# A change to a kernel

A Trainium2 kernel in Tile. Each change is traced through the code before it is run; then its result is given, and at the end why.

## The inputs

From the reference program:

~~~python
kernel_name = 'mk_metaformer_d1_conv_nchw256_00edd8'
~~~

The reference program's inputs, by name, type and shape:

~~~text
x: float32 [4, 256, 32, 32]
L0_conv_norm_w: float32 [256]
L0_conv_norm_b: float32 [256]
L0_conv_skip_scale: float32 [1]
L0_conv_m_inw: float32 [4, 256, 64]
L0_conv_m_convw: float32 [4, 128, 4]
L0_conv_m_convb: float32 [4, 128]
L0_conv_m_xpw: float32 [4, 36, 128]
L0_conv_m_dtw: float32 [4, 128, 4]
L0_conv_m_dtb: float32 [4, 128]
L0_conv_m_alog: float32 [4, 128, 16]
L0_conv_m_d: float32 [4, 128]
L0_conv_m_outw: float32 [4, 64, 128]
L0_conv_qdw_w: float32 [4, 64, 3]
L0_conv_qdw_b: float32 [4]
L0_conv_qpw_w: float32 [4, 4, 1]
L0_conv_qpw_b: float32 [4]
L0_conv_rdw_w: float32 [256, 1, 3]
L0_conv_rdw_b: float32 [256]
L0_conv_rpw_w: float32 [256, 256, 1]
L0_conv_rpw_b: float32 [256]
L0_conv_fdw_w: float32 [512, 1, 3]
L0_conv_fdw_b: float32 [512]
L0_conv_fpw_w: float32 [256, 512, 1]
L0_conv_fpw_b: float32 [256]
L0_conv_lc_w: float32 [256, 1, 3]
L0_conv_lc_b: float32 [256]
L0_conv_attn_inw: float32 [768, 256]
L0_conv_attn_inb: float32 [768]
L0_conv_attn_outw: float32 [256, 256]
L0_conv_attn_outb: float32 [256]
L0_conv_lgn_w: float32 [256]
L0_conv_lgn_b: float32 [256]
L0_conv_fc_w: float32 [256, 512]
L0_conv_fc_b: float32 [256]
L0_conv_dwc_w: float32 [256, 1, 3, 3]
L0_conv_dwc_b: float32 [256]
L0_conv_proj_w: float32 [256, 256]
L0_conv_proj_b: float32 [256]
L0_ffn_Wg: float32 [256, 8]
L0_ffn_bg: float32 [8]
L0_ffn_W1: float32 [8, 256, 1024]
L0_ffn_b1: float32 [8, 1024]
L0_ffn_W2: float32 [8, 1024, 256]
L0_ffn_b2: float32 [8, 256]
~~~

## The kernel

This version passes the check below. Parts that the changes do not touch are left out, as marked.

~~~python
from contextlib import ExitStack
import concourse.bass as bass
import concourse.tile as tile
from concourse import mybir
from concourse.bass import ds, ts
from concourse.masks import make_identity
from concourse._compat import with_exitstack
F32 = mybir.dt.float32
AF = mybir.ActivationFunctionType
ALU = mybir.AluOpType
AX = mybir.AxisListType
P = 128
C = 256
NC2 = C // P
HH = WW = 32
N = HH * WW
HALF = 512
NB, DM, DIN, DS, DTR, KC = 4, 64, 128, 16, 4, 4
NHEAD, HD = 8, 32
NE, DFF = 8, 1024
NHC = DFF // P
LEFT = KC - 1
_VECS = [
# ... lines 24 to 29 left out
_AT = {}
# ... lines 31 to 34 left out
NCOL = _ncol
SPAN, INVERSE, ADDED = 1e18, 1e12, 1e-19
LATE, LATEST = 4, 3
LOG_EXP = "natural_log_exp_and_others"
@with_exitstack
def kernel_body(ctx: ExitStack, tc: tile.TileContext, *args):
    nc = tc.nc
    B = args[0].shape[0]
    fpool = ctx.enter_context(tc.tile_pool(name="flag", bufs=1))
    sums = fpool.tile([P, 2, B * 4], F32, name="sums")
    bad = fpool.tile([1, 1], mybir.dt.int32, name="bad")
    network(tc, *args, sums=sums, bad=bad)
    again = nc.values_load(
        bad[0:1, 0:1], min_val=0, max_val=1, skip_runtime_bounds_check_because="0 or 1"
    )
    with tc.If(again > 0):
        network(tc, *args)
# ... lines 52 to 79 left out
):
    nc = tc.nc
    shifted = sums is None
    B = x.shape[0]
    cpool = ctx.enter_context(tc.tile_pool(name="consts", bufs=1))
    psum = ctx.enter_context(tc.tile_pool(name="psum", bufs=8, space=bass.MemoryType.PSUM))
    def ps_tile(name):
        return psum.tile([P, HALF], F32, tag="ps", name=name)
    dram = ctx.enter_context(tc.tile_pool(name="x1_dram", bufs=1, space=bass.MemoryType.DRAM))
    XL = [dram.tile([P, NC2, N], F32, name=f"XL_{b}") for b in range(B)]
    V = cpool.tile([P, NCOL], F32, name="V")
    nc.scalar.dma_start(V, vecs)
    def col(name, i=0, rows=slice(0, P)):
        at = _AT[name] + i
        return V[rows, at : at + 1]
    ident = cpool.tile([P, P], F32, name="ident")
    make_identity(nc, ident)
    ones_mean = cpool.tile([P, P], F32, name="ones_mean")
    nc.gpsimd.memset(ones_mean, 1.0 / C)
    eps6 = cpool.tile([P, 1], F32, name="eps6")
    nc.gpsimd.memset(eps6, 1e-6)
    eps5 = cpool.tile([P, 1], F32, name="eps5")
    nc.gpsimd.memset(eps5, 1e-5)
    eps11 = cpool.tile([P, 1], F32, name="eps11")
    nc.gpsimd.memset(eps11, 1e-11)
    added = cpool.tile([P, 1], F32, name="added")
    nc.gpsimd.memset(added, ADDED)
    one = cpool.tile([P, 1], F32, name="one")
# ... lines 108 to 112 left out
    with tc.tile_pool(name="w_conv", bufs=1) as wp, tc.tile_pool(
        name="act8", bufs=8
    ) as act8, tc.tile_pool(name="act4", bufs=7) as act4, tc.tile_pool(
        name="act2", bufs=17
    ) as act2, tc.tile_pool(name="steps", bufs=2) as actd, tc.tile_pool(
        name="steps4", bufs=6
    ) as acts, tc.tile_pool(name="rows", bufs=3) as actc, tc.tile_pool(
        name="small", bufs=1
    ) as small, tc.tile_pool(
        name="spread", bufs=2, space=bass.MemoryType.DRAM
    ) as spread:
        XN = {}
        def place_xn(b):
            xn = XN[b] = act8.tile([P, NC2, N + LEFT], F32, tag="a8", name=f"xn_{b}")
            nc.gpsimd.memset(xn[:, :, 0:LEFT], 0.0)
            for c in range(NC2):
                nc.sync.dma_start(xn[:, c, LEFT:], x[b, ts(c, P), :])
        place_xn(0)
        later = []
        def load(ap, name, eng=None):
            t = wp.tile(list(ap.shape), F32, name=name)
            if eng is None:
                later.append((t, ap))
            else:
                eng.dma_start(t, ap)
            return t
# ... lines 139 to 144 left out
        qdwT_s = wp.tile([P, NC2 * 3 * NB + 32 - NB], F32, name="qdwT_s")
        qpwT_s = wp.tile([P, C], F32, name="qpwT_s")
        qdw_b = wp.tile([P, 1], F32, name="qdw_b")
# ... lines 148 to 150 left out
        wqkT_s = wp.tile([P, NC2, 4, P], F32, name="wqkT_s")
        qk_b = wp.tile([P, 4], F32, name="qk_b")
        vb = wp.tile([P, NC2], F32, name="vb")
        ob = wp.tile([P, NC2], F32, name="ob")
        prb = wp.tile([P, NC2], F32, name="prb")
        fcm = wp.tile([P, 2 * NC2, 1], F32, name="fcm")
        fcb = wp.tile([P, NC2], F32, name="fcb")
# ... lines 158 to 232 left out
        GD, GS = DIN // 32, DS // 4
        states = [ts(i, 32) for i in range(4)]
        quads = wp.tile([P, 32], F32, name="quads")
        nc.vector.tensor_reduce(quads, ident.rearrange("p (s g) -> p g s", s=4), AX.X, ALU.add)
        A = wp.tile([P, GD, NB, GS], F32, name="A")
        inwk = wp.tile([P, NC2, KC, DIN], F32, name="inwk")
        wdt = wp.tile([P, NB, DIN], F32, name="wdt")
        al = act4.tile([P, GD, NB * DS], F32, tag="a4", name="al")
# ... lines 241 to 243 left out
        dtw_s = act4.tile([DTR, NB, DIN], F32, tag="a4", name="dtw_s")
        nc.scalar.dma_start(dtw_s, dtwT)
        def weights():
            for n in range(NB):
# ... lines 248 to 254 left out
                )
                taps = ps(f"taps_{n}")
                nc.tensor.matmul(
                    taps, ones, diag.rearrange("p k d -> p (k d)"), start=True, stop=True
# ... lines 259 to 266 left out
            for n in range(NB):
                xp = ps(f"xpw_{n}")
                nc.tensor.transpose(xp[0:DTR, 0:P], xpwT_s[:, n, 0:DTR], ident)
                xpw = a2(f"xpw_s_{n}", DTR)
                nc.scalar.copy(xpw[:, 0:P], xp[0:DTR, 0:P])
                yield 1
                wd = ps(f"wd_{n}")
                nc.tensor.matmul(wd[:, 0:P], xpw[:, 0:P], dtw_s[:, n, :], start=True, stop=True)
                nc.scalar.copy(wdt[:, n, :], wd[:, 0:P])
# ... lines 276 to 285 left out
        def ps(name):
            return psum.tile([P, HALF], F32, tag="ps", name=name)
        def a8(name):
            return act8.tile([P, NC2, N], F32, tag="a8", name=name)
        def a8_padded(name):
            t = act8.tile([P, NC2, N + 2], F32, tag="a8", name=name)
            nc.gpsimd.memset(t[:, :, 0:1], 0.0)
            nc.gpsimd.memset(t[:, :, N + 1 : N + 2], 0.0)
            return t
        def a4(name):
            return act4.tile([P, N], F32, tag="a4", name=name)
        def a2(name, rows=P):
            return act2.tile([rows, HALF], F32, tag="a2", name=name)
        def half(h):
            return ts(h, HALF)
        loaded = [None]
        def log_exp():
            if loaded[0] != LOG_EXP:
                nc.scalar.preload_act_table_set(LOG_EXP)
                loaded[0] = LOG_EXP
        def root(r, var, eps, scale=1.0):
            log_exp()
            nc.scalar.activation(r, var, AF.Ln, bias=eps, scale=scale)
            nc.scalar.activation(r, r, AF.Exp, scale=-0.5)
        def product(name, w, co, chunks):
            out = ps(name)
            for ci, chunk in enumerate(chunks):
                nc.tensor.matmul(
                    out, w[:, ci, ts(co, P)], chunk, start=(ci == 0), stop=(ci == len(chunks) - 1)
                )
            return out
        def column_mean(name, chunks):
            out = ps(name)
            for ci, chunk in enumerate(chunks):
                nc.tensor.matmul(
                    out, ones_mean, chunk, start=(ci == 0), stop=(ci == len(chunks) - 1)
                )
            return out
        def in_turn(items, make, use, lag=2, every=1):
            made, lag = [], lag // every
            for at in range(len(items) + lag):
                if at >= lag:
                    use(items[at - lag], made[at - lag])
                if at < len(items):
                    made.append(make(items[at]))
                yield every
        CO_H = [(co, h) for co in range(NC2) for h in range(2)]
        def depthwise3(dst, c, src, c_src, w, wi, bias):
            nc.scalar.activation(
                dst[:, c, :], src[:, c_src, 0:N], AF.Identity, bias=bias, scale=col(w, 3 * wi)
            )
            yield 1
            for k in (1, 2):
                nc.vector.scalar_tensor_tensor(
                    dst[:, c, :], src[:, c_src, k : k + N], col(w, 3 * wi + k), dst[:, c, :],
                    ALU.mult, ALU.add,
                )
                yield 1
        def edge(d):
            return slice(max(0, -d), HH - max(0, d)), slice(max(0, d), HH - max(0, -d))
        XM = {}
        def first_normalised():
            xn = XN[0]
            def part(c, h):
                return xn[:, c, ds(LEFT + h * HALF, HALF)]
# ... lines 351 to 377 left out
            def part(c, h):
                return xn[:, c, ds(LEFT + h * HALF, HALF)]
            yield 4
            def centre(h, mean):
                for c in range(NC2):
                    nc.vector.tensor_tensor(part(c, h), part(c, h), mean, ALU.subtract)
# ... lines 384 to 411 left out
        T = {}
        LEAD = 3
        NSTEP = GS * GD
        def where(n):
            return n // 2, slice((n % 2) * DM, (n % 2) * DM + DM)
        def project_u(b, n, h):
            c, rows = where(n)
            up = T[b, n, h, "up"] = ps(f"up_{b}_{n}_{h}")
            for k in range(KC):
                nc.tensor.matmul(
                    up, inwk[rows, c, k, :], XN[b][rows, c, ds(k + h * HALF, HALF)],
                    start=(k == 0), stop=(k == KC - 1),
                )
        def project_z(b, n, h):
            c, rows = where(n)
            zp = T[b, n, h, "zp"] = ps(f"zp_{b}_{n}_{h}")
            nc.tensor.matmul(
                zp, inwT_s[rows, c, ts(1, DIN)], XN[b][rows, c, ds(LEFT + h * HALF, HALF)],
                start=True, stop=True,
            )
        def copy_z(b, n, h):
            if h == 0:
                T[b, n, "z"] = a4(f"z_{b}_{n}")
            nc.scalar.copy(T[b, n, "z"][:, half(h)], T[b, n, h, "zp"])
        def silu(b, n):
            u = T[b, n, "u"] = a4(f"u_{b}_{n}")
            for h in range(2):
                nc.scalar.activation(
                    u[:, half(h)], T[b, n, h, "up"], AF.Silu, bias=col("convb", n)
                )
            for at in T.pop("z", []) + [(b, n, "z")]:
                nc.scalar.activation(T[at], T[at], AF.Silu)
            loaded[0] = None
            log_exp()
        def project_dt(b, n, h):
            dtp = T[b, n, h, "dtp"] = ps(f"dtp_{b}_{n}_{h}")
            nc.tensor.matmul(
                dtp, wdt[:, n, :], T[b, n, "u"][:, half(h)], start=True, stop=True
            )
        def softplus(b, n, h):
            dtp = T[b, n, h, "dtp"]
            low = T[b, n, h, "low"] = a2(f"low_{b}_{n}_{h}")
            over = T[b, n, h, "over"] = a2(f"over_{b}_{n}_{h}")
            nc.scalar.activation(low, dtp, AF.Abs, bias=col("dtb", n))
            nc.scalar.activation(over, dtp, AF.Relu, bias=col("dtb", n))
            nc.scalar.activation(low, low, AF.Exp, scale=-1.0)
            nc.scalar.activation(low, low, AF.Ln, bias=one)
        def sum_dt(b, n, h, eng=nc.gpsimd):
            both = T[b, n, h, "dt"] = actd.tile([P, 2, HALF], F32, tag="dt", name=f"dt_{b}_{n}_{h}")
            eng.tensor_tensor(both[:, 0, :], T[b, n, h, "low"], T[b, n, h, "over"], ALU.add)
        def times_u(b, n, h, eng=nc.gpsimd):
            both = T[b, n, h, "dt"]
            eng.tensor_tensor(
                both[:, 1, :], both[:, 0, :], T[b, n, "u"][:, half(h)], ALU.mult
            )
        def spread_dt(b, n, h, g):
            t = T[b, n, h, "dts", g] = acts.tile(
                [P, 2, HALF], F32, tag="dts", name=f"dts_{b}_{n}_{h}_{g}"
            )
            for r in states:
                nc.sync.dma_start(t[r], T[b, n, h, "dt"][ts(g, 32)])
        def project_c(b, n, h):
            cp = T[b, n, h, "cp"] = ps(f"cp_{b}_{n}_{h}")
            nc.tensor.matmul(
                cp[0:DS], xpwT_s[:, n, DTR + DS :], T[b, n, "u"][:, half(h)], start=True, stop=True
            )
        def copy_c(b, n, h):
            c_rows = a2(f"c_{b}_{n}_{h}", DS)
            nc.scalar.copy(c_rows, T[b, n, h, "cp"][0:DS])
            cd = T[b, n, h, "cd"] = spread.tile([DS, HALF], F32, tag="cd", name=f"cd_{b}_{n}_{h}")
            nc.sync.dma_start(cd, c_rows)
        def spread_c(b, n, h, q):
            t = T[b, n, h, "cs", q] = actc.tile([P, HALF], F32, tag="cs", name=f"cs_{b}_{n}_{h}_{q}")
            for i, r in enumerate(states):
                s = 4 * q + i
                nc.sync.dma_start(t[r], T[b, n, h, "cd"][s : s + 1, :].to_broadcast([32, HALF]))
        def spread_b(b, n, h, q):
            bs = T[b, n, h, "bs", q] = ps(f"bs_{b}_{n}_{h}_{q}")
            for i, r in enumerate(states):
                s = DTR + 4 * q + i
                nc.tensor.matmul(
                    bs[r], xpwT_s[:, n, s : s + 1].to_broadcast([P, 32]),
                    T[b, n, "u"][:, half(h)], start=True, stop=True,
                )
        def decay(b, n, h, i):
            q, g = divmod(i, GD)
            dA = T[b, n, h, "dA", i] = a2(f"dA_{b}_{n}_{h}_{i}")
            nc.scalar.activation(
                dA, T[b, n, h, "dts", g][:, 0, :], AF.Exp, scale=A[:, g, n, q : q + 1]
            )
        def step(b, n, h, i):
            q, g = divmod(i, GD)
            dBu = ps(f"dBu_{b}_{n}_{h}_{i}")
            nc.vector.tensor_tensor(
                dBu, T[b, n, h, "dts", g][:, 1, :], T[b, n, h, "bs", q], ALU.mult
            )
            hs = T[b, n, h, "hs", i] = a2(f"hs_{b}_{n}_{h}_{i}")
            if h == 0 and i == 0:
                T[b, n, "last"] = small.tile([P, NSTEP], F32, tag="last", name=f"last_{b}_{n}", bufs=2)
            last = T[b, n, "last"][:, i : i + 1]
            nc.vector.tensor_tensor_scan(
                hs, T[b, n, h, "dA", i], dBu, 0.0 if h == 0 else last, ALU.mult, ALU.add
            )
            if h == 0:
                nc.gpsimd.tensor_copy(last, hs[:, HALF - 1 : HALF])
            nc.gpsimd.tensor_tensor(hs, hs, T[b, n, h, "cs", q], ALU.mult)
        def sums_of(b, n, h, q):
            if q == 0:
                T[b, n, h, "yp"] = ps(f"yp_{b}_{n}_{h}")
            for g in range(GD):
                nc.tensor.matmul(
                    T[b, n, h, "yp"][ts(g, 32)], quads, T[b, n, h, "hs", q * GD + g],
                    start=(q == 0), stop=(q == GS - 1),
                )
        def gather(b, n, h):
            y = T[b, n, h, "y"] = a2(f"y_{b}_{n}_{h}")
            nc.vector.scalar_tensor_tensor(
                y, T[b, n, "u"][:, half(h)], col("dskip", n), T[b, n, h, "yp"], ALU.mult, ALU.add
            )
            nc.gpsimd.tensor_tensor(y, y, T[b, n, "z"][:, half(h)], ALU.mult)
        def project_out(b, n, h):
            _, rows = where(n)
            op = T[b, n, h, "op"] = ps(f"op_{b}_{n}_{h}")
            nc.tensor.matmul(op[rows], moutT_s[:, n, :], T[b, n, h, "y"], start=True, stop=True)
        def add_skip(b, n, h):
            c, rows = where(n)
            if n == 0 and h == 0:
                XM[b] = a8_padded(f"xm_{b}")
            nc.vector.scalar_tensor_tensor(
                XM[b][rows, c, ds(1 + h * HALF, HALF)], XN[b][rows, c, ds(LEFT + h * HALF, HALF)],
                col("skip", 0, rows), T[b, n, h, "op"][rows], ALU.mult, ALU.add,
            )
        before = {
            1: [(sums_of, GS - 1)], 3: [(gather,)], 6: [(project_out,)], 8: [(add_skip,)],
        }
        behind = {
            0: [(project_dt,)], 2: [(softplus,)], 4: [(sum_dt,)], 5: [(times_u,)],
            10: [(spread_dt, 0)], 11: [(spread_dt, 1)], 13: [(spread_b, 0), (spread_dt, 2), (spread_c, 0)],
            14: [(spread_dt, 3)],
        }
        group = [
            {
                3: [(project_z, 0)], 5: [(copy_z, 0)], 6: [(project_z, 1)], 8: [(copy_z, 1)],
                9: [(project_u, 0)], 10: [(project_u, 1)], 12: [(silu,)],
            },
            {3: [(project_c, 0)], 5: [(copy_c, 0)], 7: [(project_c, 1)], 9: [(copy_c, 1)]},
        ]
        parts = [(b, n, h) for b in range(B) for n in range(NB) for h in range(2)]
        def first_part():
            u = T[0, 0, "u"] = a4("u_0_0")
            for h in range(2):
# ... lines 563 to 568 left out
                if h == 0:
# ... lines 570 to 572 left out
                    times_u(0, 0, 0, nc.vector)
                    for g in range(GD):
                        spread_dt(0, 0, 0, g)
            for h in range(2):
                project_c(0, 0, h)
                copy_c(0, 0, h)
            spread_c(0, 0, 0, 0)
            spread_b(0, 0, 0, 0)
            for h in range(2):
                project_z(0, 0, h)
                copy_z(0, 0, h)
            T["z"] = [(0, 0, "z")]
            for i in range(LEAD):
                decay(0, 0, 0, i)
        def scan(at, i, stop):
            b, n, h = parts[at]
            q, g = divmod(i, GD)
            if at > 0:
                for what, *args in before.get(i, ()):
                    if parts[at - 1] not in finished:
                        what(*parts[at - 1], *args)
            if at + 1 < len(parts):
                for what, *args in behind.get(i, ()):
                    if what is not spread_b or not stop:
                        what(*parts[at + 1], *args)
            nb, nn = (b, n + 1) if n + 1 < NB else (b + 1, 0)
            if nb < B:
                for what, *args in group[h].get(i, ()):
                    what(nb, nn, *args)
            if g == 1 and q + 1 < GS:
                spread_b(b, n, h, q + 1)
            if g == 0 and q + 1 < GS:
                spread_c(b, n, h, q + 1)
            if g == 1 and q > 0:
                sums_of(b, n, h, q - 1)
            ahead = i + LEAD
            if ahead < NSTEP:
                decay(b, n, h, ahead)
            elif at + 1 < len(parts) and not stop:
                decay(*parts[at + 1], ahead - NSTEP)
            step(b, n, h, i)
        finished = set()
        def finish_part(at):
            part = parts[at]
            finished.add(part)
            sums_of(*part, GS - 1)
            yield 1
            gather(*part)
            yield 2
            project_out(*part)
            yield 1
            add_skip(*part)
            yield 1
        def resume(at):
            spread_b(*parts[at], 0)
            for i in range(LEAD):
                decay(*parts[at], i)
        XM2 = {}
        def convolutions(b):
            xl = XM2[b] = a8_padded(f"xl_{b}")
            nc.sync.dma_start(xl[:, :, 1 : N + 1], XL[b])
            yield 4
            d = [a8(f"d4_{b}_{i}") for i in range(2)]
            for c in range(NC2):
                yield from depthwise3(d[0], c, xl, c, "fdw_w", c, col("fdw_b", c))
            while not T.get(("whole", b)):
                yield 1
            xm = XM.pop(b)
            qd, qs = ps(f"qd_{b}"), a2(f"qs_{b}")
            for k in range(3):
                for i in range(4):
                    h, c = divmod(i, 2)
                    nc.tensor.matmul(
                        qd[ts(i, 32)], qdwT_s[:, ds((3 * c + k) * NB, 32)],
                        xm[:, c, ds(k + h * HALF, HALF)],
                        start=(k == 0), stop=(k == 2),
                    )
                yield 1 if k else 0
            yield 1
            nc.scalar.activation(qs, qd, AF.Identity, bias=qdw_b)
            yield 1
            def gate(c):
                gp = []
                for h in range(2):
                    gp.append(ps(f"gp_{b}_{c}_{h}"))
                    r = ts(h, 64)
                    nc.tensor.matmul(
                        gp[h], qpwT_s[r, ts(c, P)], qs[r], start=True, stop=True
                    )
                return gp
            gs = []
            def sigmoid(c, gp):
                gs.append(a4(f"g_{b}_{c}"))
                for h in range(2):
                    nc.scalar.activation(
                        gs[c][:, half(h)], gp[h], AF.Sigmoid, bias=col("qpw_b", c)
                    )
                loaded[0] = None
                log_exp()
# ... lines 672 to 679 left out
            def residual(at, r):
                co, h = at
                inner = xm[:, co, ds(1 + h * HALF, HALF)]
                nc.vector.scalar_tensor_tensor(inner, r, col("rpw_b", co), inner, ALU.add, ALU.add)
# ... lines 684 to 699 left out
            def mixed(at, r):
                co, h = at
                inner = xl[:, co, ds(1 + h * HALF, HALF)]
                nc.vector.scalar_tensor_tensor(inner, r, col("fpw_b", co), inner, ALU.add, ALU.add)
            yield from in_turn(
                CO_H, lambda at: product(
                    f"fp_{b}_{at[0]}_{at[1]}", fpwT_s, at[0],
                    [d[ci // 2][:, ci % 2, half(at[1])] for ci in range(4)],
                ), mixed, lag=2 if b == B - 1 else 4, every=1 if b == B - 1 else 2,
            )
            yield from prepared(b)
        def largest(b, g, q, k):
            each = small.tile([P, 4, N // P, 2], F32, tag="each", name=f"each_{b}_{g}")
            for i in range(4):
                r = ts(i, HD)
                for qt in range(N // P):
                    for h in range(2):
                        sp = ps(f"sp_{b}_{g}_{i}_{qt}_{h}")
                        nc.tensor.matmul(
                            sp, q[r, ts(qt, P)], k[r, half(h)], start=True, stop=True
# ... lines 720 to 723 left out
            mneg = small.tile([P, 4 * N // P, 1], F32, tag="mneg", name=f"mneg_{b}_{g}")
            nc.vector.tensor_reduce(
                mneg, each.rearrange("p i t h -> p (i t) h"), AX.X, ALU.min
            )
            tp = ps(f"mT_{b}_{g}")
            nc.tensor.transpose(tp[0 : 4 * N // P, 0:P], mneg.rearrange("p i a -> p (i a)"), ident)
            mT = small.tile([4 * N // P, P], F32, tag="mT", name=f"mT_{b}_{g}")
# ... lines 731 to 738 left out
        OT, XLOC, QKV = {}, {}, {}
        NK = N // P
        def prepared(b):
            xm2 = XM2[b]
            v8 = a8(f"v8_{b}").rearrange("p c (t x) -> p (c t) x", x=C)
            def values(t2):
                vp = ps(f"vp_{b}_{t2}")
                for t in range(2):
                    for ci in range(NC2):
                        nc.tensor.matmul(
                            vp[:, ts(t, C)], xm2[:, ci, ds(1 + (2 * t2 + t) * P, P)],
                            wvT_s[:, ci, :], start=(ci == 0), stop=(ci == NC2 - 1),
                        )
                return vp
# ... lines 753 to 772 left out
        def attention(b):
            v8, qk = QKV.pop(b)
            rows = [
                largest(b, g, qk[g][:, 0, :], qk[g][:, 1, :]) if shifted else None
                for g in range(2)
            ]
            yield 1
            steps = [(g, h, kt) for g in range(2) for h in range(2) for kt in range(NK)]
            def logits(g, h, kt):
                q, k = qk[g][:, 0, :], qk[g][:, 1, :]
                sts = [ps(f"st_{b}_{g}_{h}_{kt}_{i}") for i in range(4)]
                for i in range(4):
                    r = ts(i, HD)
                    nc.tensor.matmul(
                        sts[i], k[r, ts(kt, P)], q[r, half(h)], start=True, stop=not shifted
                    )
                    if shifted:
# ... lines 790 to 800 left out
            def sum_pair():
                kt, acc, es = pairs.pop()
                for i in range(4):
                    nc.tensor.matmul(
                        acc[ts(i, HD)], ones[:, 0:HD], es[i], start=(kt == 1), stop=(kt == NK - 1)
                    )
            def end_block(g, h, values, total):
                low, out = a2(f"low_{b}_{g}_{h}"), OT[b][g][:, half(h)]
                at = (2 * b + g) * 2 + h
                keep = [None, None] if shifted else [sums[:, i, at : at + 1] for i in range(2)]
                nc.scalar.activation(low, total, AF.Copy, accum_out=keep[0])
                nc.scalar.activation(low, low, AF.Ln, bias=added)
                nc.scalar.activation(low, low, AF.Exp, scale=-1.0, accum_out=keep[1])
                nc.vector.tensor_tensor(out, values, low, ALU.mult)
            for at, (g, h, kt) in enumerate(steps):
                es = ahead
                if at + 1 < len(steps):
                    ahead = logits(*steps[at + 1])
                if kt == 0:
                    accs = [ps(f"av_{b}_{g}_{h}_{w}") for w in range(2)]
                for i in range(4):
                    nc.tensor.matmul(
# ... lines 823 to 827 left out
                if kt % 2 == 0:
                    first = es
                else:
                    for i in range(4):
                        nc.vector.tensor_tensor(first[i], first[i], es[i], ALU.add)
                    pairs.append((kt, accs[1], first))
                    if ending:
                        end_block(*ending.pop())
                if kt == NK - 1:
                    ending.append((g, h, *accs))
                if at == len(steps) - 3:
                    T["attended", b] = True
                yield 1
            sum_pair()
            yield 1
            end_block(*ending.pop())
            yield 1
        def local(b):
            yield 3
            XLOC[b] = a8(f"xloc_{b}")
            for c in range(NC2):
                yield from depthwise3(XLOC[b], c, XM2[b], c, "lc_w", c, col("lc_b", c))
            del XM2[b]
        XC = {}
        def pace(b, ticks):
            if b == B - 1:
                T["pace",] = ticks
        def inverse_deviation(name, xc, alone):
            r = a4(f"r_{name}")
            def squares(h):
                sq = [a2(f"sq_{name}_{h}_{c}") for c in range(NC2)]
                for c in range(NC2):
                    nc.scalar.activation(sq[c], xc[:, c, half(h)], AF.Square)
                return sq
            if alone:
# ... lines 863 to 870 left out
                yield 1
            else:
                for h in range(2):
                    sq = squares(h)
# ... lines 875 to 883 left out
        def joined(b):
            xloc, oT = XLOC.pop(b), OT.pop(b)
            pace(b, PACE["product"])
            xglo = a8(f"xglo_{b}")
# ... lines 888 to 899 left out
            yield from in_turn(
# ... lines 901 to 904 left out
                lambda at, r: nc.scalar.activation(
                    xc[:, at[0], half(at[1])], r, AF.Identity, bias=fcb[:, at[0] : at[0] + 1]
                ), lag=3 if b < B - 2 else 2,
            )
            T["joining", b] = True
# ... lines 910 to 918 left out
        def around(b):
            xc = XC.pop(b)
            mv = small.tile([P, NC2, 2], F32, tag="mv", name=f"mv_{b}")
            for c in range(NC2):
                st = small.tile([P, 2, 6], F32, tag="bn", name=f"bn_{b}_{c}", bufs=2)
# ... lines 924 to 927 left out
            rs = small.tile([P, NC2, 2], F32, tag="rs", name=f"rs_{b}")
# ... lines 929 to 937 left out
            for c in range(NC2):
                xz.append(
                    act4.tile([P, HH, WW], F32, tag="a4", name=f"xz_{b}_{c}")
# ... lines 941 to 950 left out
                for k in (0, 1, 2, 3, 5, 6, 7, 8):
                    acc = xi[:, c, :].rearrange("p (i j) -> p i j", j=WW)
                    (to_i, at_i), (to_j, at_j) = (edge(d - 1) for d in divmod(k, 3))
                    nc.vector.scalar_tensor_tensor(
                        acc[:, to_i, to_j], xz[c][:, at_i, at_j], col("dwc_w", 9 * c + k),
                        acc[:, to_i, to_j], ALU.mult, ALU.add,
                    )
                    yield 1 if k % 2 else 0
        def sent_off(b):
            xc = XC.pop(b)
            if b == B - 2:
                yield 6
            def centre(h, mean):
                for c in range(NC2):
                    nc.vector.tensor_tensor(
                        xc[:, c, half(h)], xc[:, c, half(h)], mean, ALU.subtract
                    )
# ... lines 968 to 976 left out
            def residual(at, r):
                co, h = at
                inner = xr[:, co, half(h)]
                nc.vector.scalar_tensor_tensor(
                    inner, r, prb[:, co : co + 1], inner, ALU.add, ALU.add
                )
# ... lines 983 to 989 left out
            for ticks in experts.dispatch(
                b, xr, act8.tile(experts.XR, F32, tag="a8", name=f"XR_{b}"), root,
# ... lines 992 to 998 left out
        def tiles():
            order = [(s, i) for s, n in enumerate(experts.SERIES) for i in range(n)]
            order = order[: len(order) - LATE]
            got, xs, tables = {}, {}, experts.tables
            def temp(name, shape):
                return act2.tile(shape, F32, tag="a2", name=name)
            experts.count_up(0, temp)
            yield 5
            def known(n):
                return experts.counted >= B - 3 + order[n][0]
            def sent(n):
                return T.get(("sent", B - 3 + order[n][0]))
            tables_of = set()
            def table(n):
                tables_of.add(n)
                if order[n][1] == 0:
                    tables.append(experts.series(order[n][0], temp))
            def load(n):
                s, i = order[n]
                if n == 0:
                    w1 = [a8("w1_0")[:, :, 0:DFF]]
                    w2 = [a8("w2_0").rearrange("p c (k x) -> p (c k) x", x=C)]
                else:
                    w = [
                        acts.tile([P, N], F32, tag="dts", name=f"w_{n}_{k}") for k in range(3)
                    ] + [actd.tile([P, N], F32, tag="dt", name=f"w_{n}_3")]
                    w1, w2 = w[0:2], [v.rearrange("p (k c) -> p k c", c=C) for v in w[2:4]]
                b2_s = actc.tile([P, C], F32, tag="cs", name=f"b2_{n}") if n else a2("b2_0")[:, 0:C]
                got[n] = experts.load(s, i, tables[s], w1, w2, b2_s)
            def rows(n):
                s, i = order[n]
                xs[n] = act4.tile([P, 2, experts.ROW], F32, tag="a4", name=f"xs_{n}")
                experts.rows(s, i, tables[s], xs[n])
            def front(n):
                s, i = order[n]
                got[n] += experts.front(
                    n, i, tables[s], xs.pop(n),
                    act4.tile([P, NC2, experts.T], F32, tag="a4", name=f"xT_{n}"),
                )
            def ahead(n, at):
                if n == len(order):
                    return
                if n in got and len(got[n]) > 4:
                    return
                if n in xs and n in got and at >= 5:
                    front(n)
                    return
                if known(n) and n not in tables_of:
                    table(n)
                if n not in xs and sent(n):
                    rows(n)
                if n not in got and known(n):
                    load(n)
            for n in range(len(order)):
                while n not in got or len(got[n]) == 4:
                    ahead(n, NHC)
                    yield 4
                if order[n] in ((0, 2), (1, 2)):
                    experts.count_up(order[n][0] + 1, temp)
                while not T.get(("scanned",)):
                    yield 1
                while T.get(("hold",)):
                    T["held",] = True
                    yield 1
                hs = act8.tile([P, NHC, experts.T], F32, tag="a8", name=f"hs_{n}")
                for at, _ in enumerate(experts.tile(
                    n, got[n], hs, act4.tile([P, 2, C], F32, tag="a4", name=f"ys_{n}")
# ... lines 1066 to 1071 left out
        ALL = {
# ... lines 1073 to 1077 left out
        def start(*what):
            running.extend([tick, w] for w in what)
        def beat():
            nonlocal tick
            tick += 1
            for one_ in list(running):
                while one_[0] <= tick:
                    try:
                        one_[0] += max(next(one_[1]), 0)
                    except StopIteration:
                        running.remove(one_)
                        break
        def drain():
            while running:
                beat()
        def one_by_one(*what):
            for w in what:
                yield from w
        def behind_flag(flag, what):
            while not T.get(flag):
                yield 1
            yield from what
        def flagged(what, *flag):
            yield from what
            T[flag] = True
        def until(*flag):
            while not T.get(flag):
                beat()
        def whole(b):
            T["whole", b] = True
        PARTS = 2 * NB
        PACE = {
            "convolutions": 1.4, "product": 2, "norm": 1.1, "taps": 0.67, "routing": 1.2, "rows": 1
        }
        with tc.manual_schedule(engines=ALL):
# ... lines 1113 to 1116 left out
            for b in range(B):
                for p in range(PARTS):
                    at = b * PARTS + p
                    stop = b > 0 and p == PARTS // 2 - 1 or at == len(parts) - 1
                    if b == 0 and p == 1:
                        start(later_weights())
                    if b == 0 and p == 2:
                        start(normalised(1))
                    if b > 0 and p == 0:
                        start(convolutions(b - 1))
                    if at == len(parts) - 1:
                        start(tiles())
                    for i in range(NSTEP):
                        scan(at, i, stop)
                        if b > 0 and p == 0 and i == 9:
                            whole(b - 1)
                        beat()
                    if b > 0 and p == PARTS // 2 - 1:
                        drain()
                        start(
                            one_by_one(attention(b - 1), joined(b - 1)), finish_part(at),
                            one_by_one(
                                local(b - 1), *([around(b - 2)] if b > 1 else []),
                                *([normalised(b + 1)] if 1 < b < B - 1 else []),
                            ),
# ... lines 1142 to 1166 left out
    if not shifted:
        with tc.tile_pool(name="judge", bufs=1) as jp:
            most = jp.tile([P, 1], F32, name="most")
# ... lines 1170 to 1177 left out
def queue_behind(tc, ins, other):
    tc.add_manual_dep(
        ins.ins, other.ins.name,
        mybir.DependencyInfo(mybir.DependencyClass.NoSync, mybir.DependencyReason.DATA),
        reason="order of one queue",
    )
class Experts:
    T = 256
    SERIES = (8, 8, 23)
    NT = N // P
    ROW = C + 4
    XR = [P, NT, ROW]
    def __init__(self, ctx, tc, psum, B, b1, ident, eps5, ones_mean, Wg, bg, W1, W2, b2, out):
        nc = self.nc = tc.nc
        self.tc, self.psum, self.b1, self.ident, self.eps5 = tc, psum, b1, ident, eps5
        self.W1, self.W2, self.b2, self.out = W1, W2, b2, out
        self.B = B
        T, NT = self.T, self.NT
        NTOK = self.NTOK = B * N
        self.NTILE = NTOK * 2 // T + NE - 1
        PITCH = self.PITCH = NTOK + T
        self.SPARE = NE * PITCH
        md = ctx.enter_context(
            tc.tile_pool(name="moe_dram", bufs=1, space=bass.MemoryType.DRAM)
        )
        self.XS = md.tile([self.SPARE + T, self.ROW], F32, name="XS")
        self.Y = md.tile([NTOK + T, C], F32, name="Y")
        m0 = self.m0 = ctx.enter_context(tc.tile_pool(name="moe0", bufs=1))
        blank = self.blank = m0.tile([P, T // P, self.ROW], F32, name="blank")
# ... lines 1207 to 1215 left out
        Wg_s = m0.tile([P, NC2, NE], F32, name="Wg_s")
        nc.gpsimd.dma_start(Wg_s, Wg)
        bg_s = self.bg_s = m0.tile([P, NE], F32, name="bg_s")
        nc.gpsimd.dma_start(bg_s, bg.partition_broadcast(P))
        gm = psum.tile([P, HALF], F32, tag="ps", name="gm")
# ... lines 1221 to 1224 left out
        Wg_c = self.Wg_c = m0.tile([P, NC2, NE], F32, name="Wg_c")
        for c in range(NC2):
            nc.vector.tensor_tensor(Wg_c[:, c, :], Wg_s[:, c, :], gm[:, 0:NE], ALU.subtract)
        def numbers(name, pattern, base, multiplier=0):
            t = m0.tile([P, NT, NE], F32, name=name)
            nc.gpsimd.iota(
                t, pattern, base=base, channel_multiplier=multiplier,
                allow_small_or_imprecise_dtypes=True,
            )
            return t
        self.num = numbers("num", [[0, NT], [1, NE]], -NE)
        self.region = numbers("region", [[0, NT], [PITCH, NE]], 0)
        self.every = m0.tile([P, P], F32, name="every")
        nc.gpsimd.memset(self.every, 1.0)
        self.before = m0.tile([P, P], F32, name="before")
# ... lines 1240 to 1243 left out
        self.follows = m0.tile([P, NE, NT], F32, name="follows")
        nc.gpsimd.memset(self.follows, 1.0)
        nc.gpsimd.memset(self.follows[:, :, 0:1], 0.0)
        self.count = m0.tile([P, NE, B + 1], F32, name="count")
# ... lines 1248 to 1254 left out
        self.apart = m0.tile([P, 1], F32, name="apart")
        self.blank_rows(self.SPARE)
    def blank_rows(self, at):
        ins = self.nc.scalar.dma_start(
            self.XS[ds(at, self.T), :].rearrange("(n p) c -> p n c", p=P), self.blank
        )
        for other in self.sent + self.read:
            self.tc.declare_no_dep(ins.ins, other.ins, reason="no two share a row")
        self.sent.append(ins)
    def blank_ends(self):
        nc, B = self.nc, self.B
        ends = self.m0.tile([P, NE, 1], mybir.dt.int32, name="ends_i")
# ... lines 1267 to 1285 left out
        at = self.s1(f"at{tagname}")
# ... lines 1287 to 1295 left out
    def all_e(self, a):
        return a.to_broadcast([P, self.NT, NE])
    def s3(self, name):
        return self.m0.tile([P, self.NT, NE], F32, tag=name, name=name)
    def s1(self, name):
        return self.m0.tile([P, self.NT, 1], F32, tag=name, name=name)
    def dispatch(self, b, X1, XR, root, log_exp):
        nc, tc, psum, m0, NT = self.nc, self.tc, self.psum, self.m0, self.NT
        s1, s3, all_e = self.s1, self.s3, self.all_e
        def bank(name):
            return psum.tile([P, HALF], F32, tag="ps", name=name)
        mv = m0.tile([P, NT, 2], F32, tag="mv", name=f"mv_{b}")
        for t2 in range(NT // 2):
# ... lines 1309 to 1319 left out
            for t in (2 * t2, 2 * t2 + 1):
                st = m0.tile([P, 6], F32, tag="st", name=f"st_{b}_{t}", bufs=3)
# ... lines 1322 to 1358 left out
        W = NT * NE
# ... lines 1360 to 1380 left out
        tot = m0.tile([P, NE, NT], F32, tag="tot", name=f"tot_{b}")
        nc.vector.tensor_copy(tot, cp[:, W : 2 * W].rearrange("p (t e) -> p e t", e=NE))
        upto = m0.tile([P, NE, NT], F32, tag="upto", name=f"upto_{b}")
# ... lines 1384 to 1388 left out
        acc = m0.tile([P, NE, NT], F32, tag="acc", name=f"acc_{b}")
# ... lines 1390 to 1403 left out
        to = m0.tile([P, 2, NT], mybir.dt.int32, tag="to", name=f"to_{b}", bufs=2)
# ... lines 1405 to 1426 left out
    def follow(self, ins, others, reason):
        kind = mybir.DependencyInfo(
            mybir.DependencyClass.Sync, mybir.DependencyReason.DATA
        )
        for other in others:
            self.tc.add_manual_dep(ins.ins, other.ins.name, kind, reason=reason)
# ... lines 1433 to 1445 left out
    def tiles_of(self, temp, name, rows, steps):
        nc, K = self.nc, self.NTOK // self.T
        nc.vector.tensor_tensor(steps, rows.to_broadcast([P, NE, K]), steps, ALU.is_gt)
        ntile = temp(f"ntile_{name}", [P, 1, NE])
        nc.vector.tensor_reduce(ntile.rearrange("p a e -> p e a"), steps, AX.X, ALU.add)
        return ntile
    def table(self, temp, keep, name, n, ntile, which, done=None):
# ... lines 1453 to 1459 left out
        S = [P, n, NE]
# ... lines 1461 to 1478 left out
        table = self.m0.tile([P, 2, n], mybir.dt.int32, name=f"table_{name}")
# ... lines 1480 to 1484 left out
    def kept(self, name, shape):
        return self.m0.tile(shape, F32, name=name)
    def series(self, s, temp):
        nc, B, T, n = self.nc, self.B, self.T, self.SERIES[s]
        b = B - len(self.SERIES) + 1 + s
        last = b == B
        before = sum(self.SERIES[:s])
# ... lines 1492 to 1502 left out
        if last:
            self.used = self.m0.tile([P, 1], mybir.dt.int32, name="used")
# ... lines 1505 to 1516 left out
    def run(self, tables):
        tc, nc, n = self.tc, self.nc, self.SERIES[-1]
        s = len(self.SERIES) - 1
        with tc.tile_pool(name="moe2", bufs=2) as m2:
# ... lines 1521 to 1524 left out
            def whole_tile(i):
                j = self.NTILE - n + i
                w1 = m2.tile([P, NC2, DFF], F32, tag="w1", name=f"w1_{j}")
                w2 = m2.tile([P, NHC, C], F32, tag="w2", name=f"w2_{j}")
                got = self.load(
                    s, i, tables[s], [w1], [w2], m2.tile([P, C], F32, tag="b2", name=f"b2_{j}")
                )
                xs = m2.tile([P, 2, self.ROW], F32, tag="xs", name=f"xs_{j}")
                self.rows(s, i, tables[s], xs)
                got += self.front(
                    j, i, tables[s], xs, m2.tile([P, NC2, self.T], F32, tag="xT", name=f"xT_{j}")
                )
                for _ in self.tile(
                    j, got, m2.tile([P, NHC, self.T], F32, tag="hs", name=f"hs_{j}"),
                    m2.tile([P, 2, C], F32, tag="ys", name=f"ys_{j}"),
# ... lines 1540 to 1550 left out
        nc, tc, T = self.nc, self.tc, self.T
# ... lines 1552 to 1566 left out
    def load(self, s, i, table, w1, w2, b2_s):
# ... lines 1568 to 1583 left out
        b1_s = self.m0.tile([P, 1, NHC], F32, tag="b1", name=f"b1_{s}_{i}", bufs=2)
# ... lines 1585 to 1591 left out
    def front(self, j, i, table, xs, xT):
        nc, psum, m0, T = self.nc, self.psum, self.m0, self.T
        expert, _ = table
        xp = psum.tile([P, HALF], F32, tag="ps", name=f"xp_{j}")
# ... lines 1596 to 1599 left out
        late = m0.tile([P, 2, 1], F32, tag="late", name=f"late_{j}", bufs=2)
# ... lines 1601 to 1603 left out
        wgt = m0.tile([P, 2, 1], F32, tag="wgt", name=f"wgt_{j}", bufs=4)
        nc.vector.tensor_tensor(wgt, late, xs[:, :, C + 2 : C + 3], ALU.mult)
        nc.vector.tensor_tensor(wgt, wgt, xs[:, :, C + 1 : C + 2], ALU.add)
        dest = m0.tile([P, 2, 1], mybir.dt.int32, tag="dest", name=f"dest_{j}", bufs=4)
        nc.vector.tensor_copy(dest, xs[:, :, C : C + 1])
        return [xT, wgt, dest]
    def tile(self, j, got, hs, ys):
        nc, psum, T = self.nc, self.psum, self.T
        w1, w2, b2_s, b1_s, xT, wgt, dest = got
        for k2 in range(NHC // 2):
            hp = psum.tile([P, 2, T], F32, tag="ps", name=f"h_{j}_{k2}")
            for i in range(2):
                k = 2 * k2 + i
                for c in range(NC2):
                    nc.tensor.matmul(
                        hp[:, i, :], w1(c, k), xT[:, c, :], start=(c == 0), stop=(c == NC2 - 1)
                    )
            for i in range(2):
                k = 2 * k2 + i
                nc.scalar.activation(hs[:, k, :], hp[:, i, :], AF.Gelu, bias=b1_s[:, 0, k : k + 1])
            yield
        yp = psum.tile([P, HALF], F32, tag="ps", name=f"y_{j}")
        for t in range(2):
            for k in range(NHC):
                nc.tensor.matmul(
                    yp[:, ts(t, C)], hs[:, k, ts(t, P)], w2(k), start=(k == 0), stop=(k == NHC - 1)
                )
                if k % 4 == 3:
                    yield
        nc.vector.tensor_tensor(
            ys, yp[:, 0 : 2 * C].rearrange("p (t c) -> p t c", t=2),
            b2_s.rearrange("p (a c) -> p a c", a=1).to_broadcast([P, 2, C]), ALU.add,
        )
        for t in range(2):
            nc.vector.tensor_scalar(ys[:, t, :], ys[:, t, :], wgt[:, t, :], None, ALU.mult)
        added = []
        for t in range(2):
            if t:
                nc.gpsimd.memset(self.apart, 0.0)
            ins = nc.gpsimd.indirect_dma_start(
                out=self.Y[:, :],
                out_offset=bass.IndirectOffsetOnAxis(ap=dest[:, t, :], axis=0),
                in_=ys[:, t, :], in_offset=None, compute_op=ALU.add,
            )
            for other in added:
                self.tc.declare_no_dep(ins.ins, other.ins, reason="no two share a row")
            self.follow(ins, self.added, "a row may be added to by both")
            added.append(ins)
        self.added = added
    def bring_back(self, b, m2):
        nc, NT = self.nc, self.NT
        y = m2.tile([P, NT, C], F32, tag="yy", name=f"yy_{b}", bufs=self.B)
# ... lines 1656 to 1660 left out
        o = m2.tile([P, NC2, N], F32, tag="o", name=f"o_{b}")
        for h in range(2):
            for c in range(NC2):
                op = self.psum.tile([P, HALF], F32, tag="ps", name=f"op_{b}_{c}_{h}")
# ... lines 1665 to 1679 left out
    def T(w):
        return w.T.reshape(-1, P, w.shape[0]).transpose(1, 0, 2)
    def vec(v):
        return v.reshape(-1, P).T
    def taps(w):
        t = w.reshape(w.shape[0] // P, P, -1)
        return t.transpose(1, 0, 2).reshape(P, -1)
# ... lines 1687 to 1739 left out
def kernel(**inputs):
# ... lines 1741 to 1746 left out
    for name, a in _layout(inputs).items():
        a = _np.ascontiguousarray(a)
        arrays[f"in_{name}_dram"] = a
        args.append(
            nc.dram_tensor(
# ... lines 1752 to 1755 left out
    args.append(nc.dram_tensor("out_0_dram", (shape[0], C, N), F32, kind="ExternalOutput").ap())
# ... lines 1757 to 1761 left out
~~~

## The check

Each version is built for the chip and then run in the instruction-level simulator with its race detector on. The run must end, and the outputs must be finite and agree with the reference within bounds. A version can fail by a data race, a semaphore race, a deadlock, NaN or inf, wrong values, a read of memory that it has not written, or a refusal by the build. The simulator fills memory that was never written with NaN and refuses most reads of bytes that still belong to an earlier tile. Tile gives a tile its slot at its first write; tiles of one tag take their slots in the order in which the code first writes them, while other ready work may be reordered; a deadlock over slots is found when the kernel is built.

## Change 1, to the kernel above

~~~diff
--- before.py
+++ after.py
@@ -499,12 +499,16 @@
             nc.scalar.activation(
                 dA, T[b, n, h, "dts", g][:, 0, :], AF.Exp, scale=A[:, g, n, q : q + 1]
             )
+        def inflow(b, n, h, i):
+            q, g = divmod(i, GD)
+            dBu = T[b, n, h, "bs", q] if g == GD - 1 else ps(f"dBu_{b}_{n}_{h}_{i}")
+            T[b, n, h, "dBu", i] = dBu
+            nc.vector.tensor_tensor(
+                dBu, T[b, n, h, "dts", g][:, 1, :], T[b, n, h, "bs", q], ALU.mult
+            )
         def step(b, n, h, i):
             q, g = divmod(i, GD)
-            dBu = ps(f"dBu_{b}_{n}_{h}_{i}")
-            nc.vector.tensor_tensor(
-                dBu, T[b, n, h, "dts", g][:, 1, :], T[b, n, h, "bs", q], ALU.mult
-            )
+            dBu = T.pop((b, n, h, "dBu", i))
             hs = T[b, n, h, "hs", i] = a2(f"hs_{b}_{n}_{h}_{i}")
             if h == 0 and i == 0:
                 T[b, n, "last"] = small.tile([P, NSTEP], F32, tag="last", name=f"last_{b}_{n}", bufs=2)
@@ -546,8 +550,8 @@
         }
         behind = {
             0: [(project_dt,)], 2: [(softplus,)], 4: [(sum_dt,)], 5: [(times_u,)],
-            10: [(spread_dt, 0)], 11: [(spread_dt, 1)], 13: [(spread_b, 0), (spread_dt, 2), (spread_c, 0)],
-            14: [(spread_dt, 3)],
+            10: [(spread_dt, 0)], 11: [(spread_dt, 1)], 13: [(spread_dt, 2), (spread_c, 0)],
+            14: [(spread_b, 0), (spread_dt, 3)],
         }
         group = [
             {
@@ -584,9 +588,12 @@
             T["z"] = [(0, 0, "z")]
             for i in range(LEAD):
                 decay(0, 0, 0, i)
+            inflow(0, 0, 0, 0)
         def scan(at, i, stop):
             b, n, h = parts[at]
             q, g = divmod(i, GD)
+            if g == 2 and q + 1 < GS:
+                spread_b(b, n, h, q + 1)
             if at > 0:
                 for what, *args in before.get(i, ()):
                     if parts[at - 1] not in finished:
@@ -599,8 +606,6 @@
             if nb < B:
                 for what, *args in group[h].get(i, ()):
                     what(nb, nn, *args)
-            if g == 1 and q + 1 < GS:
-                spread_b(b, n, h, q + 1)
             if g == 0 and q + 1 < GS:
                 spread_c(b, n, h, q + 1)
             if g == 1 and q > 0:
@@ -610,6 +615,10 @@
                 decay(b, n, h, ahead)
             elif at + 1 < len(parts) and not stop:
                 decay(*parts[at + 1], ahead - NSTEP)
+            if i + 1 < NSTEP:
+                inflow(b, n, h, i + 1)
+            elif at + 1 < len(parts) and not stop:
+                inflow(*parts[at + 1], 0)
             step(b, n, h, i)
         finished = set()
         def finish_part(at):
@@ -627,6 +636,7 @@
             spread_b(*parts[at], 0)
             for i in range(LEAD):
                 decay(*parts[at], i)
+            inflow(*parts[at], 0)
         XM2 = {}
         def convolutions(b):
             xl = XM2[b] = a8_padded(f"xl_{b}")
~~~

### Trace

1. The diff, hunk by hunk.
- Hunk 1 adds `inflow`, which computes `dBu` one step early. For `g == GD - 1` it writes into the tile `T[b, n, h, "bs", q]`, otherwise into a new `ps` tile. `step` pops it from `T`.
- Hunk 2, `behind`: `spread_b` for the next part goes from i = 13 to i = 14.
- Hunk 3: `first_part` ends with `inflow(0, 0, 0, 0)`, and `scan` issues `spread_b(q + 1)` at g = 2, before the `before` work.
- Hunk 4 drops the g = 1 call of `spread_b`.
- Hunk 5: `scan` calls `inflow` for i + 1, or for step 0 of the next part, before `step(i)`.
- Hunk 6: `resume` ends with `inflow(*parts[at], 0)`.
Tag `ps` (8 banks), the `dts` readers and the keys of `T` are touched. No shape changes.

2. Constants: GD = 128 // 32 = 4, GS = 16 // 4 = 4, NSTEP = 16, LEAD = 3. A `ps` tile is [128, 512] fp32, 2 KiB, one bank.

3. Does every `step` find its key? In part 0, `first_part` stores `(0,0,0,"dBu",0)`. `scan(0, 0)` stores index 1 and pops index 0. `scan(0, 7)` stores 8 and pops 7. `scan(0, 15)` stores index 0 of part 1 and pops 15. The key written as `T[b, n, h, "dBu", i]` is the same tuple as the popped `(b, n, h, "dBu", i)`. For a `stop` part, i = 15 skips the next part's `inflow`, and `resume` supplies it. The call of `resume` is left out, but the unchanged `elif ... not stop` around `decay` already needs it there for dA 0 to 2. Each index is stored once and popped once.

4. Is `bs` produced before `inflow` reads it? Trip i = 0: `inflow(1)` reads bs 0, from `first_part`. Trip i = 2: `spread_b(q=1)` is issued first, and `inflow(3)` still uses bs 0. Trip i = 3: `inflow(4)` has q = 1, g = 0 and reads bs 1, written at i = 2. Trip i = 10 produces bs 3, read from `inflow(12)` at i = 11. Trip i = 14 issues the next part's bs 0 through `behind`; trip i = 15 reads it in `inflow(*parts[at + 1], 0)`. Under `stop`, `if what is not spread_b or not stop` skips it, and `resume` issues `spread_b` ahead of its `inflow`. The matmuls fill all four groups of 32 rows, so the full tile is written.

5. Does the in-place write destroy a value that is still wanted? bs q is read for g = 0, 1, 2, 3 in that order, all by VectorE. At i = 2, `inflow(3)` reads bs 0 and writes bs 0; g = 0, 1 and 2 were issued at the previous part's end, i = 0 and i = 1. Afterwards only the scan of step 3 reads that bank. No later line reads `"bs", 0`. Input and output are the identical access pattern, element by element, so no shifted overlap exists. The VectorE page of the Trainium skill limits the mode that splits a tensor in halves to single-source operations in SBUF; this one has two sources and a PSUM operand. In-place overwriting is sound.

6. Are the operands legal? The multiply takes `dts` from SBUF and `bs` from PSUM and writes 4-byte PSUM. The PSUM page of the Trainium skill permits one PSUM tensor input for a VectorE instruction and 4-byte writes. The scan still has dA in SBUF and dBu in PSUM. `spread_b` uses `start=True, stop=True`, so a reused bank is overwritten, whatever VectorE left there.

7. Is the multiply to scan order safe on VectorE? That page's neighbour in the Trainium skill, on VectorE, warns that same-engine read after write is not safe without a semaphore. Both accesses go through a Tile tile, so the dependency is tracked and the semaphore generated. More instructions now sit between writer and reader than before. PE writes bs q + 1 in another live tile, hence another bank, so no bank conflict with the VectorE reads.

8. Are `dts` data ready and their slots free? The next part's `dts 0` is first written at i = 10 and read at i = 15. For the current part, `inflow(12 + g)` reads slot g at i = 11 + g, one trip sooner than before. With 6 slots, i = 10 and 11 use the two spare ones; i = 13 wants the slot of g = 0, whose last readers are `decay(12)` at i = 9 and `inflow(12)` at i = 11; i = 14 wants that of g = 1, last read at i = 12. `dts 3` of the next part arrives at i = 14 and is first read by its `inflow(3)`. No slot waits on something behind it.

9. `ps` slots: does the look-ahead overfill 8 banks? Count of bs plus dBu inside a scan, new code: g = 0: bs q, dBu i, dBu i + 1 = 3. g = 1: 3. g = 2: bs q, dBu, bs q + 1 = 3, and `inflow` allocates nothing. g = 3: bs q (as dBu), bs q + 1, new dBu = 3. Old code: 2 at g = 0, otherwise 3. So the peak is unchanged.

10. With the rest, i = 6 in a part with h = 0: bs 1, dBu 6, bs 2, op, zp, yp = 6; old: bs 1, bs 2, dBu, op, zp, yp = 6. i = 10: bs 2, dBu 10, bs 3, up, up, yp = 6; old 6. i = 11: bs 2, bs 3, up, up, yp, dBu 12 = 6; old 6. i = 0: bs, dBu 0, yp, dtp, dBu 1 = 5; old 4. The worst scan stays at 6.

11. Between scans, where `beat` runs the other generators: old counts of bs plus dBu are 1, 2, 2, 1 after g = 0, 1, 2, 3; new are 2, 2, 2, 2. The total after i = 11 is 5 against 4, after i = 7 it is 5 against 4, after i = 10 it is 5 in both. So a generator may find one bank fewer at some beats, though never fewer than the old minimum of 3.

12. Can that close a cycle? `in_turn` with lag 2 holds 2 banks between beats, and with lag 4, every 2, also 2. 2 + 5 = 7 leaves one to make progress. `gate` may hold more, but `sigmoid` frees its banks on ScalarE. `logits` makes 4 `st` banks; `attention` holds `accs` besides. If the scan has resumed after "attended", accs 2 + bs + dBu 1 + dtp + 4 `st` come to 9. The code freeing `st` in `logits` is left out; `es = ahead` shows it returns finished values, so its banks need not await the later scan on VectorE. That count delays work, and no printed line turns it into a cycle. The pacing of `joined`, `sent_off`, `dispatch` and the lines around `resume` is partly left out, so this remains the open risk.

13. Do values change? The same product feeds the same scan with the same `last` and dA; `sums_of` is untouched. `last` is written by GpSimd in h = 0 and read in h = 1, as before. Nothing finite differs.

14. Weighing. Keys, data order, operand legality and `dts` slots all close. The riskiest new access is the in-place write of bs at g = 3, closed by the issue of g = 0, 1, 2 before it and by no later read of `"bs", q`. The remaining hazard is a slot cycle on `ps` at beats after g = 0 and g = 3, where one more bank is held; the unchanged peak of 6 speaks against it. The forecast is a pass, with deadlock as the next possibility.

Verdict before the run: it passes the check (chance of passing: 79 in 100).

### Result

The version passed the check. It also gave the right result on a Trainium2 chip.

## Why change 1 passed

A near version deadlocked:

~~~text
DeadlockException: Deadlock detected!
Tile dBu_1_1_0_7_2971 (needed by I-2972, InstTensorTensor from kernel.py::505) is waiting for a slot of tag 'ps' of pool 'psum' (bufs=8); all of that tag's slots are held by bs_1_1_0_1_2877, bs_1_1_0_2_2942, dBu_1_1_0_6_2954, fp_0_0_0_2919, fp_0_0_1_2960, op_1_0_1_2965, yp_1_1_0_2947, zp_1_2_1_2967.
Tile dts_1_1_1_2_3084 (needed by I-3085, InstDMACopy from kernel.py::472) is waiting for a slot of tag 'dts' of pool 'steps4' (bufs=6); all of that tag's slots are held by dts_1_1_0_0_2763, dts_1_1_0_1_2778, dts_1_1_0_2_2810, dts_1_1_0_3_2834, dts_1_1_1_0_3034, dts_1_1_1_1_3052.
[cut]
~~~

From that version to this one:

~~~diff
--- before.py
+++ after.py
@@ -502,5 +502,6 @@
         def inflow(b, n, h, i):
             q, g = divmod(i, GD)
-            dBu = T[b, n, h, "dBu", i] = ps(f"dBu_{b}_{n}_{h}_{i}")
+            dBu = T[b, n, h, "bs", q] if g == GD - 1 else ps(f"dBu_{b}_{n}_{h}_{i}")
+            T[b, n, h, "dBu", i] = dBu
             nc.vector.tensor_tensor(
                 dBu, T[b, n, h, "dts", g][:, 1, :], T[b, n, h, "bs", q], ALU.mult
@@ -550,6 +551,6 @@
         behind = {
             0: [(project_dt,)], 2: [(softplus,)], 4: [(sum_dt,)], 5: [(times_u,)],
-            10: [(spread_dt, 0)], 11: [(spread_dt, 1)], 13: [(spread_b, 0), (spread_dt, 2), (spread_c, 0)],
-            14: [(spread_dt, 3)],
+            10: [(spread_dt, 0)], 11: [(spread_dt, 1)], 13: [(spread_dt, 2), (spread_c, 0)],
+            14: [(spread_b, 0), (spread_dt, 3)],
         }
         group = [
@@ -592,4 +593,6 @@
             b, n, h = parts[at]
             q, g = divmod(i, GD)
+            if g == 2 and q + 1 < GS:
+                spread_b(b, n, h, q + 1)
             if at > 0:
                 for what, *args in before.get(i, ()):
@@ -604,6 +607,4 @@
                 for what, *args in group[h].get(i, ()):
                     what(nb, nn, *args)
-            if g == 1 and q + 1 < GS:
-                spread_b(b, n, h, q + 1)
             if g == 0 and q + 1 < GS:
                 spread_c(b, n, h, q + 1)
~~~

One of the tightest places, and the one in the message below, is the trip i = 6 of a part with h = 0, where `project_out`, `project_z` and the `inflow` for step 7 meet while `in_turn` holds two convolution results.

In the near version that `inflow` always took a new `ps` tile. Its message names the waiter, `dBu_1_1_0_7_2971`, and eight holders: two `bs`, `dBu_1_1_0_6_2954`, two `fp`, `op`, `yp`, `zp`. The ninth tile finds no slot. Every release comes later in the code:
- `dBu` 6 goes with `step(6)`, issued after `inflow(7)`.
- `bs` 1 is read by that `inflow` itself, and `bs` 2 from `inflow(8)` on, issued at i = 7.
- `yp` goes with `gather`, issued in the next part.
- `op` and `zp` go at i = 8.
- The `fp` tiles go in a later `beat()`, through `mixed` on VectorE.

The `dts_1_1_1_2_3084` entry is likely a consequence: its slot also waits on reads behind the blocked instruction.

Here step 7 has g = 3, so `dBu = T[b, n, h, "bs", q] if g == GD - 1 else ...` reuses `bs` 1. The same moment needs 6 + 2 = 8 slots, exactly `bufs=8`. The reuse is sound because g = 3 is the last reader of `bs` q as an input, and input and output patterns are identical.

The deciding rule, that a first write must wait for one of 8 slots, comes from the code (`bufs=8`) and the message.

The trace in hindsight. The forecast was right. Steps 9 and 10 decided it: at g = 2 "`inflow` allocates nothing", and trip i = 6 holds 6 as before. Step 5 closed the in-place write.

Step 8 is false in "is first read by its `inflow(3)`": `decay(3)`, issued at trip 0 of that part, reads `dts` 3 before `inflow(3)` at trip 2. Its "read at i = 15" also passes over `decay(0)` of the next part, which reads `dts` 0 at i = 13. Both slips are harmless, since each tile is written before that read.

Step 12 combined the two `in_turn` banks only with the 5 between scans. It never formed 6 + 2 = 8 inside trip 6, the moment in the near message. Its `attention` count rested on left-out lines of `logits`. The result settles that doubt and the one about `resume`: the build found no slot cycle.

To carry over. When a result is computed one step earlier into a shared PSUM tag, add the live tiles inside the busiest trip to those other generators hold, and, where the sum exceeds `bufs` and `manual_schedule` fixes the engines' order, check that the releases do not all stand behind the new allocation in code order.
